# A change to a kernel

A Trainium2 kernel in Tile. Each change is traced through the code before it is run; then its result is given, and at the end why.

## The inputs

The reference program's inputs, by name, type and shape:

~~~text
L0_attn_x: float32 [2, 2048, 256]
L0_attn_Wq: float32 [256, 256]
L0_attn_Wk: float32 [256, 256]
L0_attn_Wv: float32 [256, 512]
L0_attn_Wg: float32 [256, 512]
L0_attn_Wgk1: float32 [256, 16]
L0_attn_Wgk2: float32 [16, 256]
L0_attn_bgk2: float32 [256]
L0_attn_Wo: float32 [512, 256]
L0_attn_g_norm_weight: float32 [128]
L0_ffn_Wr: float32 [256, 8]
L0_ffn_W1: float32 [8, 256, 384]
L0_ffn_W2: float32 [8, 384, 256]
L0_ffn_W3: float32 [8, 256, 384]
L1_attn_ln_gamma: float32 [256]
L1_attn_ln_beta: float32 [256]
L1_attn_W_in: float32 [256, 1024]
L1_attn_conv_w: float32 [512, 1, 4]
L1_attn_conv_b: float32 [512]
L1_attn_A_log: float32 [16]
L1_attn_B_mat: float32 [16, 512]
L1_attn_C_mat: float32 [512, 16]
L1_attn_D_vec: float32 [512]
L1_attn_Wd: float32 [512, 512]
L1_attn_bd: float32 [512]
L1_attn_W_out: float32 [512, 256]
L1_ffn_Wq: float32 [2048, 256]
L1_ffn_keys: float32 [8, 128, 2, 128]
L1_ffn_W_in: float32 [512, 256]
L1_ffn_W_out: float32 [256, 512]
L1_ffn_in_a: float32 [4096, 256]
L1_ffn_in_b: float32 [4096, 512]
L1_ffn_out_a: float32 [4096, 512]
L1_ffn_out_b: float32 [4096, 256]
L2_attn_W_ret: float32 [256, 256]
L2_attn_b_ret: float32 [256]
L2_attn_ln1_scale: float32 [256]
L2_attn_ln1_bias: float32 [256]
L2_attn_W1: float32 [256, 1024]
L2_attn_b1: float32 [1024]
L2_attn_W2: float32 [1024, 256]
L2_attn_b2: float32 [256]
L2_attn_ln2_scale: float32 [256]
L2_attn_ln2_bias: float32 [256]
L2_ffn_k0: bool [512, 1024]
L2_ffn_k1: bool [1024, 1024]
L2_ffn_k2: bool [1024, 256]
L2_ffn_s0: float32 []
L2_ffn_s1: float32 []
L2_ffn_s2: float32 []
L3_attn_q_proj_weight: float32 [256, 256]
L3_attn_k_proj_weight: float32 [256, 256]
L3_attn_v_proj_weight: float32 [256, 256]
L3_attn_o_proj_weight: float32 [256, 256]
L3_ffn_theta: float32 [256, 256]
L3_ffn_phi: float32 [256, 256]
L3_ffn_theta_noise: float32 [256, 256]
L3_ffn_phi_noise: float32 [256, 256]
~~~

## The kernel

This version passes the check below. Parts that the changes do not touch are left out, as marked.

~~~python
from contextlib import ExitStack
import concourse.bass as bass
import concourse.tile as tile
from concourse import mybir
from concourse._compat import with_exitstack
F32 = mybir.dt.float32
U32 = mybir.dt.uint32
U8 = mybir.dt.uint8
BF16 = mybir.dt.bfloat16
AF = mybir.ActivationFunctionType
ALU = mybir.AluOpType
AX = mybir.AxisListType
P = 128
B, S, D = 2, 2048, 256
T = B * S
NT = T // P
EPS = 1e-5
LEVELS = (64, 32, 16, 8, 4, 2, 1)
# ... lines 19 to 24 stand in the diff
                  ("b_ret", 2), ("b1", 8)):
    PP[_name] = _at
    _at += _n
NPP = _at
ROW = {}
_at = 0
for _name, _n in (("gnw", 128), ("ln1s", 256), ("ln1b", 256), ("b2", 256), ("ln2s", 256),
                  ("ln2b", 256), ("s", 3)):
# ... lines 33 to 40 stand in the diff
    n = len(pairs)
    for i, (lhsT, rhs) in enumerate(pairs):
        nc.tensor.matmul(out, lhsT, rhs, start=(i == 0), stop=(i == n - 1))
def norm(g, pool, src, dst, nt):
    nc = g.nc
    st = pool.tile([P, nt, 6], F32, name="ln_st", tag="ln_st")
    mv = pool.tile([P, nt, 2], F32, name="ln_mv", tag="ln_mv")
    for i in range(nt):
        nc.vector.bn_stats(st[:, i, :], src[:, i, :])
        nc.vector.bn_aggr(mv[:, i, :], st[:, i, :])
    rs = pool.tile([P, nt], F32, name="ln_rs", tag="ln_rs")
    nc.scalar.activation(rs, mv[:, :, 1], AF.Sqrt, bias=g.eps)
    nc.vector.reciprocal(rs, rs)
    for i in range(nt):
        nc.vector.tensor_scalar(dst[:, i, :], src[:, i, :], mv[:, i, 0:1], rs[:, i : i + 1],
                                ALU.subtract, ALU.mult)
def turn(g, src, dst, nt, scale=None, bias=None):
    nc = g.nc
    for c in range(2):
        ps = g.psum()
        for i in range(nt):
            nc.tensor.transpose(ps[:, i * P : (i + 1) * P], src[:, i, c * P : (c + 1) * P], g.ident)
        if scale is not None:
            nc.vector.tensor_scalar(dst[:, c, :], ps[:, : nt * P], scale[:, c : c + 1],
                                    bias[:, c : c + 1], ALU.mult, ALU.add)
        elif c == 0:
            nc.scalar.copy(dst[:, c, :], ps[:, : nt * P])
        else:
            nc.vector.tensor_copy(dst[:, c, :], ps[:, : nt * P])
def wload(g, name, cols, src):
# ... lines 71 to 322 stand in the diff
    nt = TB // P
    with ExitStack() as es:
        wp = es.enter_context(tc.tile_pool(name="l1a", bufs=1))
        wk = es.enter_context(tc.tile_pool(name="l1b", bufs=1))
        bt = wp.tile([P, 4, 16], F32, name="bt")
        nc.sync.dma_start(bt, a["l1_bt"])
        ct = wp.tile([16, 512], F32, name="ct")
        nc.sync.dma_start(ct, a["l1_ct"])
        na = wp.tile([16, 1], F32, name="na")
        nc.sync.dma_start(na, a["l1_alog"])
        nc.scalar.activation(na, na, AF.Exp)
        nc.vector.tensor_scalar(na, na, -1.0, None, ALU.mult)
        inv = wp.tile([P, 16], F32, name="inv")
        nc.vector.memset(inv, 1.0 / 512)
        wi = wload(g, "l1_wi", 2048, a["l1_wi"]).rearrange("p (k n) -> p k n", k=2)
        wd = wload(g, "l1_wd", 2048, a["l1_wd"]).rearrange("p (k n) -> p k n", k=4)
        wc = wload(g, "l1_wc", 2048, a["l1_wc"])
        wout = wc[:, 0:1024].rearrange("p (k n) -> p k n", k=4)
        fwi = wc[:, 1024:2048].rearrange("p (k n) -> p k n", k=2)
        wq = [wload(g, f"l1_wq{p}", 2048, a["l1_wq"][p]).rearrange("p (k n) -> p k n", k=2) for p in range(2)]
        keys = wload(g, "l1_keys", 2048, a["l1_keys"]).rearrange("p (m n) -> p m n", m=16)
        fwo = wload(g, "l1_fwo", 1024, a["l1_fwo"])[:, :1024].rearrange("p (k n) -> p k n", k=4)
# ... lines 345 to 347 left out
        for b in range(B):
            prev_xr = prev_hs = None
            for blk in range(S // TB):
                tok = b * S + blk * TB
                ti = tok // P
                xb = g.x[:, ti : ti + nt, :]
                xt = g.xT[:, :, tok : tok + TB]
                xn = wk.tile([P, nt, D], F32, name="xn1", tag="xn1", bufs=2)
# ... lines 356 to 379 left out
                xs = wk.tile([P, 4, TB], F32, name="xs", tag="xs")
# ... lines 381 to 389 left out
                la = wk.tile([P, 4, TB], F32, name="la1", tag="la1")
                for m2 in range(2):
                    ps = g.psum()
                    for i in range(2):
# ... lines 394 to 396 left out
                        nc.scalar.activation(la[:, m, :], ps[:, i * TB : (i + 1) * TB], AF.Abs,
                                             bias=pcol("bd", m))
# ... lines 399 to 407 left out
                pd = g.psum()
# ... lines 409 to 425 left out
                        nc.vector.scalar_tensor_tensor(xs[:, m, :], xs[:, m, :], pcol("D", m),
                                                       ps[:, i * TB : (i + 1) * TB], ALU.mult, ALU.add)
# ... lines 428 to 436 left out
def layer1_ffn(g, a, wk, xn, xt, xb, wq, keys, fwi, fwo, nt, TB):
# ... lines 438 to 441 left out
        ps = g.psum()
# ... lines 443 to 448 left out
        ps = g.psum()
# ... lines 450 to 464 left out
    for j in range(nt):
# ... lines 466 to 471 left out
        for h in range(8):
            G = wk.tile([P, 768], F32, name="G1", tag="G1", bufs=5)
# ... lines 474 to 479 left out
        ps = g.psum()
# ... lines 481 to 488 left out
        for h in range(8):
            G = wk.tile([P, 768], F32, name="G1", tag="G1", bufs=5)
# ... lines 491 to 495 left out
def layer2_attn(g, tc, a):
    nc = g.nc
    TB = 512
    nt = 4
    def row(name):
# ... lines 501 to 503 left out
    with ExitStack() as es:
        wk = es.enter_context(tc.tile_pool(name="l2a", bufs=1))
        wr = wload(g, "l2_wr", 512, a["l2_wr"])[:, :512].rearrange("p (k n) -> p k n", k=2)
        w1 = wload(g, "l2_w1", 2048, a["l2_w1"]).rearrange("p (k n) -> p k n", k=2)
        w2 = wload(g, "l2_w2", 2048, a["l2_w2"]).rearrange("p (k n) -> p k n", k=8)
# ... lines 509 to 565 left out
    TB = 512
    with ExitStack() as es:
        wk = es.enter_context(tc.tile_pool(name="l2b", bufs=1))
# ... lines 569 to 581 left out
        w1 = [wsl[k // 2][:, (k % 2) * 1024 : (k % 2 + 1) * 1024] for k in range(8)]
        w2 = wsl[4].rearrange("p (k n) -> p k n", k=8)
# ... lines 584 to 615 left out
    th = pool.tile([P, 4, 512], F32, name="th")
# ... lines 617 to 631 left out
def layer3_ffn(g, tc, a):
    nc = g.nc
    with ExitStack() as es:
        wk = es.enter_context(tc.tile_pool(name="l3f", bufs=2))
        cs = wk.tile([P, 2, 512], F32, name="cs", bufs=1)
        with tc.tile_pool(name="l3p", bufs=1) as pw:
# ... lines 638 to 653 left out
def layer3_attn(g, tc, a, out):
    nc = g.nc
    NQ = S // P
    with ExitStack() as es:
        wk = es.enter_context(tc.tile_pool(name="l3a", bufs=2))
# ... lines 659 to 662 left out
        wo = g.w3b[:, 1024:2048].rearrange("p (h n) -> p h n", h=4)
        sel = g.cst[:, CST["sel"] : CST["sel"] + P]
        one16 = g.cst[:, CST["one16"] : CST["one16"] + 1]
# ... lines 666 to 668 left out
        nc.vector.tensor_copy(mkb, g.cst[:, CST["maskq"] : CST["maskq"] + P])
# ... lines 670 to 686 left out
        def project(n8):
            G = Group()
# ... lines 689 to 693 left out
            def qk(n, w, k, st):
                def go():
                    dst = G.kT if w else G.qT
                    if k == 0:
                        st["ps"] = v_tile()
                    c = w * 512 + G.hg * P
                    nc.tensor.matmul(st["ps"], wqk[:, k, c : c + P],
                                     g.xT[:, k, G.b * S + n * 512 : G.b * S + (n + 1) * 512],
                                     start=(k == 0), stop=(k == 1))
                    if k == 1:
                        nc.scalar.activation(dst[:, n * 512 : (n + 1) * 512], st["ps"], AF.Identity,
                                             bias=one16 if w else 0.0)
# ... lines 706 to 710 left out
                        st["ps"] = v_tile()
# ... lines 712 to 728 left out
        def greatest(G, fill):
# ... lines 730 to 732 left out
            for qi in range(NQ):
                nk = (qi + 1) * P
                for ch in range((nk + 511) // 512):
# ... lines 736 to 738 left out
                    two = [s_tile(), s_tile()]
# ... lines 740 to 757 left out
        def fold(G, mp, n):
            mn = mns[n % 2]
            st = {}
            def one():
                nc.vector.tensor_reduce(mn.rearrange("p t (j e) -> p t j e", e=32)[:, :, :, 16],
                                        mp[:, 4 * n : 4 * n + 4], AX.X, ALU.min)
            def two():
                st["ps"] = v_tile()
                for i in range(4):
                    nc.tensor.transpose(st["ps"][:, i * P : (i + 1) * P], mn[:, i, :], g.ident)
            def three():
                qv = G.qT[:, n * 512 : (n + 1) * 512]
                nc.vector.tensor_tensor(qv, qv, st["ps"], ALU.add)
# ... lines 771 to 775 left out
        def divide(G, qb, av, out_pieces, direct):
# ... lines 777 to 780 left out
                st["ps"] = v_tile()
# ... lines 782 to 786 left out
            def prod(i2):
                def go():
                    ps = v_tile()
                    for i in range(2):
                        ii = 2 * i2 + i
# ... lines 792 to 804 left out
        def exponentials(G, late, direct):
# ... lines 806 to 810 left out
            for qb, kt, first, last in units:
                c0 = max(0, kt - 4 * qb) * P
                two = [s_tile(), s_tile()]
# ... lines 814 to 841 left out
        with tc.manual_schedule():
# ... lines 843 to 846 left out
            for n8 in range(8):
# ... lines 848 to 854 left out
                G = nxt
# ... lines 856 to 858 left out
def four_layers(ctx: ExitStack, tc: tile.TileContext, a, out):
    nc = tc.nc
    g = Ctx()
    g.nc = nc
    keep = ctx.enter_context(tc.tile_pool(name="keep", bufs=1))
    g.cst = keep.tile([P, NCST], F32, name="cst")
    nc.sync.dma_start(g.cst, a["cst"])
    g.ident = g.cst[:, 0:P]
    g.x = keep.tile([P, NT, D], F32, name="x")
    g.xT = keep.tile([P, 2, T], F32, name="xT")
    xin = a["x"].rearrange("b (n p) d -> p (b n) d", p=P)
    for n in range(8):
        nc.scalar.dma_start(g.x[:, 4 * n : 4 * n + 4, :], xin[:, 4 * n : 4 * n + 4, :])
    g.rows = keep.tile([P, NROW], F32, name="rows")
    nc.scalar.dma_start(g.rows, a["rows"].to_broadcast([P, NROW]))
    g.pp = keep.tile([P, NPP], F32, name="pp")
    nc.scalar.dma_start(g.pp, a["pp"])
    g.eps = keep.tile([P, 1], F32, name="eps")
# ... lines 877 to 887 stand in the diff
        w3 = ctx.enter_context(tc.tile_pool(name="w3", bufs=1))
        g.w3a = w3.tile([P, 2048], F32, name="w3a")
        nc.sync.dma_start(g.w3a, a["l3_wqk"])
        g.w3b = w3.tile([P, 2048], F32, name="w3b")
        nc.sync.dma_start(g.w3b, a["l3_wvo"])
        layer3_ffn(g, tc, a)
    layer3_attn(g, tc, a, out.rearrange("b (n p) d -> p (b n) d", p=P))
def _layout(v):
    import numpy as np
    def km(w):
        k, n = w.shape
        return np.ascontiguousarray(w.reshape(k // P, P, n).transpose(1, 0, 2).reshape(P, -1))
    def cat(*ws):
        return np.concatenate(ws, axis=1)
    def pc(x):
        return x.reshape(-1, P).T
    def heads(w):
        o = np.zeros((w.shape[0], 16, 32), w.dtype)
        o[:, :, :16] = w.reshape(w.shape[0], 16, 16)
        return o.reshape(w.shape[0], 512)
    f = np.float32
    i = np.arange(P)
# ... lines 910 to 919 stand in the diff
        cst8[:, n * 64 : (n + 1) * 64] = (i[:, None] // (2 * m) == c[None, :] // m) & (i[:, None] % (2 * m) < m)
    cst8[:, 7 * 64 :] = np.eye(P, dtype=bool)
    d = {"x": v["L0_attn_x"], "cst": cst, "cst8": cst8}
    d["l0_wA"] = km(cat(v["L0_attn_Wq"], v["L0_attn_Wk"], v["L0_attn_Wv"]))
    d["l0_wB"] = cat(km(v["L0_attn_Wg"]), km(v["L0_attn_Wo"]))
# ... lines 925 to 932 stand in the diff
    d["l1_bt"] = km(v["L1_attn_B_mat"].T).reshape(P, 4, 16)
    d["l1_ct"] = v["L1_attn_C_mat"].T
    d["l1_alog"] = v["L1_attn_A_log"].reshape(16, 1)
    wq = v["L1_ffn_Wq"].T
    d["l1_wq"] = np.stack([km(wq[:, :1024]), km(wq[:, 1024:])])
    d["l1_keys"] = v["L1_ffn_keys"].transpose(3, 2, 0, 1).reshape(P, -1)
    d["l1_fwo"] = km(v["L1_ffn_W_out"].T)
    d["tab_in"] = cat(v["L1_ffn_in_a"], v["L1_ffn_in_b"])
    d["tab_out"] = cat(v["L1_ffn_out_a"], v["L1_ffn_out_b"])
    d["l2_wr"] = km(v["L2_attn_W_ret"])
    d["l2_w1"] = km(v["L2_attn_W1"])
    d["l2_w2"] = km(v["L2_attn_W2"])
    k0, k1, k2 = (v[f"L2_ffn_k{n}"] for n in range(3))
    d["l2_k0"] = np.stack([km(k0[:256]), km(k0[256:])], axis=1)
    d["l2_k12"] = np.stack([km(k1[256 * q : 256 * (q + 1)]) for q in range(4)] + [km(k2)])
    d["l3_wqk"] = km(cat(heads(v["L3_attn_q_proj_weight"].T), heads(v["L3_attn_k_proj_weight"].T)))
    d["l3_wvo"] = cat(km(heads(v["L3_attn_v_proj_weight"].T)), km(heads(v["L3_attn_o_proj_weight"]).T))
    d["l3_th"] = np.stack([km(v["L3_ffn_" + n]) for n in ("theta", "theta_noise", "phi", "phi_noise")], axis=1)
    d["pp"] = cat(pc(v["L1_attn_ln_gamma"]), pc(v["L1_attn_ln_beta"]),
# ... lines 952 to 954 left out
    d["rows"] = np.concatenate(
        [v["L0_attn_g_norm_weight"], v["L2_attn_ln1_scale"], v["L2_attn_ln1_bias"], v["L2_attn_b2"],
         v["L2_attn_ln2_scale"], v["L2_attn_ln2_bias"]]
        + [np.reshape(v[f"L2_ffn_s{n}"], (1,)) for n in range(3)])[None]
# ... lines 959 to 975 left out
~~~

## The check

Each version is built for the chip and then run in the instruction-level simulator with its race detector on. The run must end, and the outputs must be finite and agree with the reference within bounds. A version can fail by a data race, a semaphore race, a deadlock, NaN or inf, wrong values, a read of memory that it has not written, or a refusal by the build. The simulator fills memory that was never written with NaN and refuses most reads of bytes that still belong to an earlier tile. Tile gives a tile its slot at its first write; tiles of one tag take their slots in the order in which the code first writes them, while other ready work may be reordered; a deadlock over slots is found when the kernel is built.

## Change 1, to the kernel above

~~~diff
--- before.py
+++ after.py
@@ -19,6 +19,9 @@
 NEG = -1e30
 TINY = 2.0 ** -116
 SLOT = 2048
+TB0 = 256
+MB = 256
+NBLK = 2 * T // MB + 7
 PP = {}
 _at = 0
 for _name, _n in (("gamma", 2), ("beta", 2), ("conv_w", 16), ("conv_b", 4), ("D", 4), ("bd", 4),
@@ -33,8 +36,9 @@
     ROW[_name] = _at
     _at += _n
 NROW = _at
-CST = {"ident": 0, "maskq": 128, "maskk": 256, "sel": 384, "one16": 512, "iota8": 513}
-NCST = 521
+CST = {"ident": 0, "maskq": 128, "tri": 256, "sel": 384, "one16": 512, "iota8": 513, "iotab": 521,
+       "iotap": 560}
+NCST = 561
 class Ctx:
     pass
 def mm(nc, out, pairs):
@@ -71,252 +75,345 @@
     t = g.w.tile([P, SLOT], F32, name=name, tag="w")
     g.nc.sync.dma_start(t[:, :cols], src)
     return t
-def layer0_attn(g, tc, a):
-    nc = g.nc
-    TB = 256
-    nch = TB // P
+def layer0(g, tc, a):
+    nc = g.nc
+    xgd = tc.dram_tile([NBLK * MB, D], F32, name="xgd")
+    yd = tc.dram_tile([NBLK * MB, D], F32, name="yd")
     with ExitStack() as es:
-        wp = es.enter_context(tc.tile_pool(name="gla1", bufs=1))
-        wk = es.enter_context(tc.tile_pool(name="gla2", bufs=2))
-        wA = wload(g, "l0_wA", 2048, a["l0_wA"]).rearrange("p (k n) -> p k n", k=2)
-        wB = wload(g, "l0_wB", 2048, a["l0_wB"])
-        wg = wB[:, 0:1024].rearrange("p (k n) -> p k n", k=2)
-        wo = wB[:, 1024:2048].rearrange("p (h n) -> p h n", h=4)
-        gk1 = wp.tile([P, 2, 16], F32, name="gk1")
-        nc.sync.dma_start(gk1, a["l0_gk1"])
-        gk2 = wp.tile([17, 256], F32, name="gk2")
-        nc.sync.dma_start(gk2, a["l0_gk2"])
-        lm = wp.tile([P, 7 * 64 + P], U8, name="lm")
-        nc.sync.dma_start(lm, a["cst8"])
-        cm = wp.tile([P, 2 * TB], F32, name="cm")
-        nc.vector.memset(cm, 1.0)
-        nc.vector.memset(cm.rearrange("p (n m) -> p n m", m=P)[:, :, 0:1], 0.0)
-        gnw = g.rows[:, ROW["gnw"] : ROW["gnw"] + P]
-        ATs = []
-        for i in range(2):
-            t = wp.tile([P, 2, 2 * nch, P], F32, name=f"AT{i}")
-            nc.gpsimd.memset(t, 0.0)
-            ATs.append(t)
-        for b in range(B):
-            St = wk.tile([P, 2, P], F32, name="St", tag="St", bufs=4)
-            nc.vector.memset(St, 0.0)
-            for blk in range(S // TB):
-                tok = b * S + blk * TB
-                ti = tok // P
-                AT = ATs[blk % 2]
-                xt = g.xT[:, :, tok : tok + TB]
-                if blk % 2 == 0:
-                    first_norm(g, wk, ti)
-                qT = wk.tile([P, 2, TB], F32, name="qT", tag="qT")
-                kT = wk.tile([P, 2, TB], F32, name="kT", tag="kT")
-                for dst, off in ((qT, 0), (kT, 256)):
-                    ps = g.psum()
-                    for c in range(2):
-                        mm(nc, ps[:, c * TB : (c + 1) * TB],
-                           [(wA[:, k, off + c * P : off + (c + 1) * P], xt[:, k, :]) for k in range(2)])
-                    if off == 0:
-                        nc.scalar.activation(dst.rearrange("p c n -> p (c n)"), ps, AF.Copy, scale=0.125)
-                    else:
-                        nc.vector.tensor_copy(dst.rearrange("p c n -> p (c n)"), ps)
-                v = wp.tile([P, nch, 512], F32, name="v", tag="v", bufs=1)
-                sg = wp.tile([P, nch, 512], F32, name="sg", tag="sg", bufs=1)
-                for i in range(nch):
-                    ps = g.psum()
-                    mm(nc, ps, [(xt[:, k, i * P : (i + 1) * P], wA[:, k, 512:1024]) for k in range(2)])
-                    nc.vector.tensor_copy(v[:, i, :], ps)
-                    ps = g.psum()
-                    mm(nc, ps, [(xt[:, k, i * P : (i + 1) * P], wg[:, k, :]) for k in range(2)])
-                    nc.scalar.activation(sg[:, i, :], ps, AF.Silu)
-                sg3 = sg.rearrange("p i (h d) -> p (i h) d", d=P)
-                nc.gpsimd.tensor_tensor(sg3, sg3, gnw.unsqueeze(1).to_broadcast([P, 4 * nch, P]), ALU.mult)
-                ps = g.psum()
-                mm(nc, ps[0:16, 0:TB], [(gk1[:, k, :], xt[:, k, :]) for k in range(2)])
-                z1 = wk.tile([17, TB], F32, name="z1", tag="z1")
-                nc.gpsimd.memset(z1, 1.0)
-                nc.vector.tensor_copy(z1[0:16, :], ps[0:16, 0:TB])
-                pz = g.psum()
-                for c in range(2):
-                    mm(nc, pz[:, c * TB : (c + 1) * TB], [(gk2[:, c * P : (c + 1) * P], z1)])
-                la = wk.tile([P, 2 * TB], F32, name="la", tag="la", bufs=1)
-                nc.scalar.activation(la, pz, AF.Abs)
-                nc.scalar.activation(la, la, AF.Exp, scale=-1.0)
-                lr = wk.tile([P, 2 * TB], F32, name="lr", tag="E")
-                nc.vector.tensor_scalar(lr, la, 1.0, 1.0, ALU.add, ALU.subtract)
-                nc.gpsimd.tensor_tensor(lr, la, lr, ALU.subtract)
-                nc.scalar.activation(la, la, AF.Ln, bias=g.one)
-                nc.gpsimd.tensor_tensor(la, la, lr, ALU.add)
-                nc.vector.scalar_tensor_tensor(la, pz, 0.0, la, ALU.min, ALU.subtract)
-                G = wk.tile([P, 2 * TB], F32, name="G", tag="G")
-                nc.vector.tensor_tensor_scan(G, cm, la, 0.0, ALU.mult, ALU.add)
-                eG = wk.tile([P, 2, TB], F32, name="eG", tag="eG")
-                nc.scalar.activation(eG.rearrange("p c n -> p (c n)"), G, AF.Exp, scale=1.0 / 16)
-                qh = wk.tile([P, 2, TB], F32, name="qh", tag="qh")
-                nc.vector.tensor_tensor(qh, qT, eG, ALU.mult)
-                kh = wk.tile([P, 2, TB], F32, name="kh", tag="kh", bufs=1)
-                kh3 = kh.rearrange("p c (i m) -> p (c i) m", m=P)
-                G3 = G.rearrange("p (n m) -> p n m", m=P)
-                nc.vector.tensor_tensor(kh3, G3[:, :, P - 1 : P].to_broadcast([P, 2 * nch, P]), G3, ALU.subtract)
-                nc.scalar.activation(kh, kh, AF.Exp, scale=1.0 / 16)
-                nc.gpsimd.tensor_tensor(kh, kh, kT, ALU.mult)
-                ps = g.psum()
-                for c in range(2):
-                    for i in range(nch):
-                        n = c * nch + i
-                        nc.tensor.transpose(ps[:, n * P : (n + 1) * P], kh[:, c, i * P : (i + 1) * P], g.ident)
-                ks = wk.tile([P, 2, nch, P], F32, name="ks", tag="ks", bufs=1)
-                nc.scalar.copy(ks.rearrange("p c i d -> p (c i d)"), ps)
-                pd = g.psum()
-                for c in range(2):
-                    for i in range(nch):
-                        n = c * nch + i
-                        for r in range(2):
-                            nc.tensor.matmul(pd[r * 64 : (r + 1) * 64, n * P : (n + 1) * P],
-                                             ks[:, c, i, r * 64 : (r + 1) * 64],
-                                             v[:, i, (2 * c + r) * P : (2 * c + r + 1) * P],
-                                             start=True, stop=True)
-                states = [St]
-                for i in range(nch):
-                    Sn = wk.tile([P, 2, P], F32, name="St", tag="St", bufs=4)
-                    for c in range(2):
-                        n = c * nch + i
-                        nc.vector.scalar_tensor_tensor(
-                            Sn[:, c, :], St[:, c, :], eG[:, c, (i + 1) * P - 1 : (i + 1) * P],
-                            pd[:, n * P : (n + 1) * P], ALU.mult, ALU.add)
-                    St = Sn
-                    states.append(Sn)
-                for li, m in enumerate(LEVELS):
-                    nb = 2 * TB // (2 * m)
-                    Gv = G.rearrange("p (n t m) -> p n t m", t=2, m=m)
-                    ref = Gv[:, :, 0, m - 1 : m].to_broadcast([P, nb, m])
-                    E = wk.tile([P, 2 * TB], F32, name="E", tag="E")
-                    Ev = E.rearrange("p (n t m) -> p n t m", t=2, m=m)
-                    nc.vector.tensor_tensor(Ev[:, :, 0, :], ref, Gv[:, :, 0, :], ALU.subtract)
-                    nc.vector.tensor_tensor(Ev[:, :, 1, :], Gv[:, :, 1, :], ref, ALU.subtract)
-                    nc.scalar.activation(E, E, AF.Exp, scale=1.0 / 16)
-                    qt = wk.tile([P, TB], F32, name="qt", tag="qt")
-                    qv = qT.rearrange("p c n -> p (c n)").rearrange("p (n t m) -> p n t m", t=2, m=m)
-                    nc.vector.tensor_tensor(qt.rearrange("p (n m) -> p n m", m=m), qv[:, :, 1, :],
-                                            Ev[:, :, 1, :], ALU.mult)
-                    nc.gpsimd.tensor_tensor(E, E, kT.rearrange("p c n -> p (c n)"), ALU.mult)
-                    for r in range(2):
-                        ps = g.psum()
-                        for n in range(2 * nch):
-                            nc.tensor.matmul(ps[:, n * 64 : (n + 1) * 64],
-                                             E[r * 64 : (r + 1) * 64, n * P : (n + 1) * P],
-                                             qt[r * 64 : (r + 1) * 64, n * 64 : (n + 1) * 64],
-                                             start=True, stop=True)
-                        nc.vector.copy_predicated(
-                            AT[:, r].rearrange("p e (n t m) -> p e n t m", t=2, m=m)[:, :, :, 1, :],
-                            lm[:, li * 64 : (li + 1) * 64].unsqueeze(1).to_broadcast([P, 2 * nch, 64])
-                            .rearrange("p e (n m) -> p e n m", m=m),
-                            ps[:, : 2 * nch * 64].rearrange("p (e n m) -> p e n m", e=2 * nch, m=m))
-                for r in range(2):
-                    ps = g.psum()
-                    for c in range(2):
-                        for i in range(nch):
-                            n = c * nch + i
-                            nc.tensor.matmul(ps[:, n * P : (n + 1) * P],
-                                             kT[r * 64 : (r + 1) * 64, c, i * P : (i + 1) * P],
-                                             qT[r * 64 : (r + 1) * 64, c, i * P : (i + 1) * P],
-                                             start=True, stop=True)
-                    nc.vector.copy_predicated(
-                        AT[:, r], lm[:, 7 * 64 :].unsqueeze(1).to_broadcast([P, 2 * nch, P]),
-                        ps.rearrange("p (e m) -> p e m", m=P))
-                o = wk.tile([P, nch, 4, P], F32, name="o", tag="o", bufs=1)
-                for i in range(nch):
-                    for r in range(2):
-                        ps = g.psum()
-                        for c in range(2):
-                            h = 2 * c + r
-                            nc.tensor.matmul(ps[:, c * P : (c + 1) * P], AT[:, r, c * nch + i, :],
-                                             v[:, i, h * P : (h + 1) * P], start=True, stop=False)
-                            nc.tensor.matmul(ps[:, c * P : (c + 1) * P],
-                                             qh[r * 64 : (r + 1) * 64, c, i * P : (i + 1) * P],
-                                             states[i][r * 64 : (r + 1) * 64, c, :], start=False, stop=True)
-                        nc.scalar.copy(o[:, i].rearrange("p (c r) d -> p c r d", r=2)[:, :, r, :],
-                                       ps[:, : 2 * P].rearrange("p (c d) -> p c d", c=2))
-                o3 = o.rearrange("p i h d -> p (i h) d")
-                sq = wk.tile([P, 4 * nch, P], F32, name="sq", tag="sq", bufs=1)
-                nc.gpsimd.tensor_tensor(sq, o3, o3, ALU.mult)
-                rr = wk.tile([P, 4 * nch], F32, name="rr", tag="rr")
-                nc.vector.tensor_reduce(rr, sq, AX.X, ALU.add)
-                nc.scalar.activation(rr, rr, AF.Sqrt, bias=g.eps, scale=1.0 / P)
-                nc.vector.reciprocal(rr, rr)
-                nc.vector.tensor_tensor(o3, o3, rr.unsqueeze(2).to_broadcast([P, 4 * nch, P]), ALU.mult)
-                nc.gpsimd.tensor_tensor(o3, o3, sg3, ALU.mult)
-                py = g.psum()
-                for i in range(nch):
-                    ps = g.psum()
-                    for h in range(4):
-                        nc.tensor.transpose(ps[:, h * P : (h + 1) * P], o[:, i, h, :], g.ident)
-                    oT = wk.tile([P, 4, P], F32, name="oT", tag="oT")
-                    nc.scalar.copy(oT.rearrange("p h t -> p (h t)"), ps)
-                    mm(nc, py[:, i * D : (i + 1) * D], [(oT[:, h, :], wo[:, h, :]) for h in range(4)])
-                xs = g.x[:, ti : ti + nch, :].rearrange("p i d -> p (i d)")
-                nc.vector.tensor_tensor(xs, xs, py, ALU.add)
-def first_norm(g, pool, ti):
-    xn = pool.tile([P, 4, D], F32, name="xn0", tag="xn0", bufs=1)
-    norm(g, pool, g.x[:, ti : ti + 4, :], xn, 4)
-    turn(g, xn, g.xT[:, :, ti * P : (ti + 4) * P], 4)
-def layer0_moe(g, tc, a):
-    nc = g.nc
-    TB = 512
-    NB = T // TB
-    with ExitStack() as es:
-        wp = es.enter_context(tc.tile_pool(name="moe1", bufs=1))
-        wk = es.enter_context(tc.tile_pool(name="moe2", bufs=2))
-        wr = wp.tile([P, 2, 8], F32, name="wr")
+        pg = es.enter_context(tc.tile_pool(name="pg", bufs=5, space=bass.MemoryType.PSUM))
+        pe = es.enter_context(tc.tile_pool(name="pe", bufs=3, space=bass.MemoryType.PSUM))
+        g.psum = lambda: pg.tile([P, 512], F32, name="ps_g", tag="m")
+        g.psum2 = lambda: pe.tile([P, 512], F32, name="ps_e", tag="m")
+        rt = es.enter_context(tc.tile_pool(name="route", bufs=1, side="right"))
+        r = route(g, tc, a, rt, xgd)
+        with ExitStack() as es2:
+            att = Attn0(g, es2, tc, a)
+            mo = es.enter_context(tc.tile_pool(name="moe", bufs=2, side="right", reuse_waits="tile"))
+            done = 0
+            for n in range(S // TB0):
+                for b in range(B):
+                    att.block(b, n)
+                    step = 2 * n + b + 1
+                    while done < (step - 2) * NBLK / 14:
+                        expert_block(g, a, mo, r, done, xgd, yd)
+                        done += 1
+        yw = es.enter_context(tc.tile_pool(name="mix", bufs=6, reuse_waits="tile"))
+        for t in range(NT):
+            for j in range(2):
+                y = yw.tile([P, D], F32, name="yg", tag="yg")
+                nc.gpsimd.indirect_dma_start(y, None, yd, bass.IndirectOffsetOnAxis(ap=r.pos[:, j, t : t + 1], axis=0))
+                nc.vector.scalar_tensor_tensor(g.x[:, t, :], y, r.wt[j][:, t : t + 1], g.x[:, t, :],
+                                               ALU.mult, ALU.add)
+def route(g, tc, a, rt, xgd):
+    nc = g.nc
+    r = Ctx()
+    r.pos = rt.tile([P, 2, NT], U32, name="pos")
+    r.wi = rt.tile([P, NBLK], U32, name="wi")
+    r.wt = [rt.tile([P, NT], F32, name=f"wt{j}") for j in range(2)]
+    cst = g.cst
+    with tc.tile_pool(name="route2", bufs=1, side="right") as wk:
+        wr = wk.tile([P, 2, 8], F32, name="wr")
         nc.sync.dma_start(wr, a["l0_wr"])
-        top = wp.tile([P, NT, 8], F32, name="top")
-        idx = wp.tile([P, NT, 8], U32, name="idx")
-        for n in range(NB):
-            ps = g.psum()
+        zero = wk.tile([P, 6 * D], F32, name="zero")
+        nc.gpsimd.memset(zero, 0.0)
+        rows = xgd.rearrange("(p q r) d -> p q (r d)", p=P, r=6)
+        for q in range(NBLK * MB // P // 6):
+            nc.sync.dma_start(rows[:, q, :], zero)
+        xn = wk.tile([P, NT, D], F32, name="xn0")
+        top = wk.tile([P, NT, 8], F32, name="top")
+        idx = wk.tile([P, NT, 8], U32, name="idx")
+        for n in range(NT // 4):
+            t4 = slice(4 * n, 4 * n + 4)
+            norm(g, wk, g.x[:, t4, :], xn[:, t4, :], 4)
+            turn(g, xn[:, t4, :], g.xT[:, :, n * 512 : (n + 1) * 512], 4)
+            ps = g.psum2()
             for i in range(4):
                 mm(nc, ps[:, i * 8 : (i + 1) * 8],
                    [(g.xT[:, k, (4 * n + i) * P : (4 * n + i + 1) * P], wr[:, k, :]) for k in range(2)])
             for i in range(4):
                 nc.vector.max(top[:, 4 * n + i, :], ps[:, i * 8 : (i + 1) * 8])
                 nc.vector.max_index(idx[:, 4 * n + i, :], top[:, 4 * n + i, :], ps[:, i * 8 : (i + 1) * 8])
-        e = wp.tile([P, NT], F32, name="e")
+        e = r.wt[1]
         nc.vector.tensor_tensor(e, top[:, :, 1], top[:, :, 0], ALU.subtract)
         nc.scalar.activation(e, e, AF.Exp)
-        w1 = wp.tile([P, NT], F32, name="w1")
-        nc.vector.tensor_scalar(w1, e, 1.0, None, ALU.add)
-        nc.vector.reciprocal(w1, w1)
-        nc.vector.tensor_tensor(e, e, w1, ALU.mult)
-        fi = wp.tile([P, NT, 2], F32, name="fi")
-        nc.vector.tensor_copy(fi, idx[:, :, 0:2])
-        iota = g.cst[:, CST["iota8"] : CST["iota8"] + 8].unsqueeze(1).to_broadcast([P, NT, 8])
-        comb = wp.tile([P, NT, 8], F32, name="comb")
-        c2 = wp.tile([P, NT, 8], F32, name="c2")
-        for t, j, wt in ((comb, 0, w1), (c2, 1, e)):
-            nc.vector.tensor_tensor(t, iota, fi[:, :, j : j + 1].to_broadcast([P, NT, 8]), ALU.is_equal)
-            nc.vector.tensor_tensor(t, t, wt.unsqueeze(2).to_broadcast([P, NT, 8]), ALU.mult)
-        nc.vector.tensor_tensor(comb, comb, c2, ALU.add)
-        for ex in range(8):
-            w13 = wload(g, f"w13_{ex}", 1536, a["l0_w13"][ex])[:, :1536].rearrange("p (k n) -> p k n", k=2)
-            w2 = wload(g, f"w2_{ex}", 768, a["l0_w2"][ex])[:, :768].rearrange("p (k n) -> p k n", k=3)
-            for n in range(NB):
-                xt = g.xT[:, :, n * TB : (n + 1) * TB]
-                act = wk.tile([P, 3, TB], F32, name="act", tag="act")
-                for c in range(3):
-                    ph = g.psum()
-                    mm(nc, ph, [(w13[:, k, c * P : (c + 1) * P], xt[:, k, :]) for k in range(2)])
-                    pg = g.psum()
-                    mm(nc, pg, [(w13[:, k, 384 + c * P : 384 + (c + 1) * P], xt[:, k, :]) for k in range(2)])
-                    nc.scalar.activation(act[:, c, :], ph, AF.Silu)
-                    nc.vector.tensor_tensor(act[:, c, :], act[:, c, :], pg, ALU.mult)
-                for i2 in range(2):
-                    py = g.psum()
-                    for i in range(2):
-                        ii = 2 * i2 + i
-                        mm(nc, py[:, i * D : (i + 1) * D],
-                           [(act[:, c, ii * P : (ii + 1) * P], w2[:, c, :]) for c in range(3)])
-                    for i in range(2):
-                        ii = 4 * n + 2 * i2 + i
-                        nc.vector.scalar_tensor_tensor(g.x[:, ii, :], py[:, i * D : (i + 1) * D],
-                                                       comb[:, ii, ex : ex + 1], g.x[:, ii, :],
-                                                       ALU.mult, ALU.add)
+        nc.vector.tensor_scalar(r.wt[0], e, 1.0, None, ALU.add)
+        nc.vector.reciprocal(r.wt[0], r.wt[0])
+        nc.vector.tensor_tensor(e, e, r.wt[0], ALU.mult)
+        fi = wk.tile([P, 2, NT], F32, name="fi")
+        nc.vector.tensor_copy(fi, idx[:, :, 0:2].rearrange("p t j -> p j t"))
+        iota = cst[:, CST["iota8"] : CST["iota8"] + 8].unsqueeze(2).to_broadcast([P, 8, NT])
+        oh = [wk.tile([P, 8, NT], F32, name=f"oh{j}") for j in range(3)]
+        for j in range(2):
+            nc.vector.tensor_tensor(oh[j], iota, fi[:, j : j + 1, :].to_broadcast([P, 8, NT]), ALU.is_equal)
+        nc.vector.tensor_tensor(oh[2], oh[0], oh[1], ALU.add)
+        one = wk.tile([P, P], F32, name="ones")
+        nc.gpsimd.memset(one, 1.0)
+        ps = g.psum2()
+        o2 = oh[2].rearrange("p e t -> p (e t)")
+        nc.tensor.matmul(ps[:, 0:256], cst[:, CST["tri"] : CST["tri"] + P], o2, start=True, stop=True)
+        nc.tensor.matmul(ps[:, 256:512], one, o2, start=True, stop=True)
+        keepon = wk.tile([P, 8, NT], F32, name="keepon")
+        nc.gpsimd.memset(keepon, 1.0)
+        nc.gpsimd.memset(keepon[:, :, 0:1], 0.0)
+        inc = wk.tile([P, 8, NT], F32, name="inc")
+        nc.vector.tensor_tensor_scan(inc.rearrange("p e t -> p (e t)"), keepon.rearrange("p e t -> p (e t)"),
+                                     ps[:, 256:512], 0.0, ALU.mult, ALU.add)
+        nb = wk.tile([P, 8], F32, name="nb")
+        nc.vector.tensor_scalar(nb, inc[:, :, NT - 1], 1.0 / MB, 0.5 - 0.5 / MB, ALU.mult, ALU.add)
+        nc.vector.tensor_scalar(nb, nb, 8388608.0, None, ALU.add)
+        nc.vector.tensor_scalar(nb, nb, 8388608.0, None, ALU.subtract)
+        end = wk.tile([P, 8], F32, name="end")
+        nc.vector.tensor_tensor_scan(end, one[:, 0:8], nb, 0.0, ALU.mult, ALU.add)
+        nc.vector.tensor_tensor(nb, end, nb, ALU.subtract)
+        incf = inc.rearrange("p e t -> p (e t)")
+        nc.vector.tensor_tensor(incf, incf, ps[:, 256:512], ALU.subtract)
+        nc.vector.tensor_tensor(incf, incf, ps[:, 0:256], ALU.add)
+        nc.vector.scalar_tensor_tensor(inc, nb.unsqueeze(2).to_broadcast([P, 8, NT]), float(MB), inc,
+                                       ALU.mult, ALU.add)
+        pf = wk.tile([P, 2, NT], F32, name="pf")
+        for j in range(2):
+            nc.vector.tensor_tensor(oh[j], oh[j], inc, ALU.mult)
+            nc.vector.tensor_reduce(pf[:, j, :], oh[j].rearrange("p e t -> p t e"), AX.X, ALU.add)
+        nc.vector.tensor_copy(r.pos, pf)
+        for t in range(NT):
+            for j in range(2):
+                ins = nc.gpsimd.indirect_dma_start(xgd, bass.IndirectOffsetOnAxis(ap=r.pos[:, j, t : t + 1], axis=0),
+                                                   xn[:, t, :], None)
+                if t or j:
+                    tc.declare_no_dep(ins.ins, group="deal", reason="no two tokens share a row")
+                tc.add_to_no_dep_group("deal", ins.ins)
+        cmp = wk.tile([P, NBLK, 8], F32, name="cmp")
+        blk = cst[:, CST["iotab"] : CST["iotab"] + NBLK]
+        nc.vector.tensor_tensor(cmp, end.unsqueeze(1).to_broadcast([P, NBLK, 8]),
+                                blk.unsqueeze(2).to_broadcast([P, NBLK, 8]), ALU.is_le)
+        be = wk.tile([P, NBLK], F32, name="be")
+        nc.vector.tensor_reduce(be, cmp, AX.X, ALU.add)
+        nc.vector.tensor_scalar(be, be, 7.0, float(P), ALU.min, ALU.mult)
+        nc.vector.tensor_scalar(r.wi, be, cst[:, CST["iotap"] : CST["iotap"] + 1], None, ALU.add)
+    return r
+def expert_block(g, a, mo, r, n, xgd, yd):
+    nc = g.nc
+    W = mo.tile([P, 2304], F32, name="we", tag="we")
+    nc.gpsimd.indirect_dma_start(W, None, a["l0_w"], bass.IndirectOffsetOnAxis(ap=r.wi[:, n : n + 1], axis=0))
+    w13 = W[:, 0:1536].rearrange("p (k n) -> p k n", k=2)
+    w2 = W[:, 1536:2304].rearrange("p (k n) -> p k n", k=3)
+    xg = mo.tile([P, 2, D], F32, name="xg", tag="xg")
+    rows = slice(n * MB, (n + 1) * MB)
+    nc.sync.dma_start(xg, xgd[rows, :].rearrange("(i p) d -> p i d", p=P))
+    xt = mo.tile([P, 2, MB], F32, name="xgT", tag="xgT")
+    ps = g.psum2()
+    for k in range(2):
+        for i in range(2):
+            nc.tensor.transpose(ps[:, (2 * k + i) * P : (2 * k + i + 1) * P], xg[:, i, k * P : (k + 1) * P], g.ident)
+    nc.scalar.copy(xt.rearrange("p k n -> p (k n)"), ps)
+    act = mo.tile([P, 3, MB], F32, name="act", tag="act")
+    for c in range(3):
+        ps = g.psum2()
+        h, u = ps[:, 0:MB], ps[:, MB : 2 * MB]
+        mm(nc, h, [(w13[:, k, c * P : (c + 1) * P], xt[:, k, :]) for k in range(2)])
+        mm(nc, u, [(w13[:, k, 384 + c * P : 384 + (c + 1) * P], xt[:, k, :]) for k in range(2)])
+        th = mo.tile([P, MB], F32, name="th", tag="th")
+        nc.scalar.activation(th, h, AF.Tanh, scale=0.5)
+        nc.vector.scalar_tensor_tensor(th, th, 1.0, h, ALU.add, ALU.mult)
+        nc.vector.scalar_tensor_tensor(act[:, c, :], th, 0.5, u, ALU.mult, ALU.mult)
+    ps = g.psum2()
+    for i in range(2):
+        mm(nc, ps[:, i * D : (i + 1) * D], [(act[:, c, i * P : (i + 1) * P], w2[:, c, :]) for c in range(3)])
+    y = mo.tile([P, 2, D], F32, name="ye", tag="ye")
+    nc.scalar.copy(y.rearrange("p i d -> p (i d)"), ps)
+    nc.sync.dma_start(yd[rows, :].rearrange("(i p) d -> p i d", p=P), y)
+class Attn0:
+    def __init__(self, g, es, tc, a):
+        nc = g.nc
+        self.g, self.nch = g, TB0 // P
+        wp = self.wp = es.enter_context(tc.tile_pool(name="gla1", bufs=1))
+        self.wk = es.enter_context(tc.tile_pool(name="gla2", bufs=2))
+        wA = wp.tile([P, 2048], F32, name="l0_wA")
+        nc.sync.dma_start(wA, a["l0_wA"])
+        self.wA = wA.rearrange("p (k n) -> p k n", k=2)
+        wB = wp.tile([P, 2048], F32, name="l0_wB")
+        nc.sync.dma_start(wB, a["l0_wB"])
+        self.wg = wB[:, 0:1024].rearrange("p (k n) -> p k n", k=2)
+        self.wo = wB[:, 1024:2048].rearrange("p (h n) -> p h n", h=4)
+        self.gk1 = wp.tile([P, 2, 16], F32, name="gk1")
+        nc.sync.dma_start(self.gk1, a["l0_gk1"])
+        self.gk2 = wp.tile([17, 256], F32, name="gk2")
+        nc.sync.dma_start(self.gk2, a["l0_gk2"])
+        self.lm = wp.tile([P, 7 * 64 + P], U8, name="lm")
+        nc.sync.dma_start(self.lm, a["cst8"])
+        self.cm = wp.tile([P, 2 * TB0], F32, name="cm")
+        nc.vector.memset(self.cm, 1.0)
+        nc.vector.memset(self.cm.rearrange("p (n m) -> p n m", m=P)[:, :, 0:1], 0.0)
+        self.ATs = []
+        for i in range(2):
+            t = wp.tile([P, 2, 2 * self.nch, P], F32, name=f"AT{i}")
+            nc.gpsimd.memset(t, 0.0)
+            self.ATs.append(t)
+        self.St = [None, None]
+    def block(self, b, blk):
+        g, nch, wk, wA, wg, wo, lm, TB = self.g, self.nch, self.wk, self.wA, self.wg, self.wo, self.lm, TB0
+        nc = g.nc
+        gnw = g.rows[:, ROW["gnw"] : ROW["gnw"] + P]
+        if blk == 0:
+            self.St[b] = wk.tile([P, 2, P], F32, name="St", tag="St", bufs=5)
+            nc.gpsimd.memset(self.St[b], 0.0)
+        St = self.St[b]
+        tok = b * S + blk * TB
+        ti = tok // P
+        AT = self.ATs[b]
+        xt = g.xT[:, :, tok : tok + TB]
+        qT = wk.tile([P, 2, TB], F32, name="qT", tag="qT")
+        kT = wk.tile([P, 2, TB], F32, name="kT", tag="kT")
+        for dst, off in ((qT, 0), (kT, 256)):
+            ps = g.psum()
+            for c in range(2):
+                mm(nc, ps[:, c * TB : (c + 1) * TB],
+                   [(wA[:, k, off + c * P : off + (c + 1) * P], xt[:, k, :]) for k in range(2)])
+            nc.scalar.activation(dst.rearrange("p c n -> p (c n)"), ps, AF.Copy, scale=1.0 if off else 0.125)
+        v = wk.tile([P, nch, 512], F32, name="v", tag="v")
+        sg = wk.tile([P, nch, 512], F32, name="sg", tag="sg")
+        for i in range(nch):
+            ps = g.psum()
+            mm(nc, ps, [(xt[:, k, i * P : (i + 1) * P], wA[:, k, 512:1024]) for k in range(2)])
+            nc.scalar.copy(v[:, i, :], ps)
+            ps = g.psum()
+            mm(nc, ps, [(xt[:, k, i * P : (i + 1) * P], wg[:, k, :]) for k in range(2)])
+            nc.scalar.activation(sg[:, i, :], ps, AF.Tanh, scale=0.5)
+            nc.vector.scalar_tensor_tensor(sg[:, i, :], sg[:, i, :], 1.0, ps, ALU.add, ALU.mult)
+        sg3 = sg.rearrange("p i (h d) -> p (i h) d", d=P)
+        nc.gpsimd.tensor_tensor(sg3, sg3, gnw.unsqueeze(1).to_broadcast([P, 4 * nch, P]), ALU.mult)
+        ps = g.psum()
+        mm(nc, ps[0:16, 0:TB], [(self.gk1[:, k, :], xt[:, k, :]) for k in range(2)])
+        z1 = wk.tile([17, TB], F32, name="z1", tag="z1")
+        nc.gpsimd.memset(z1, 1.0)
+        nc.vector.tensor_copy(z1[0:16, :], ps[0:16, 0:TB])
+        pz = g.psum()
+        for c in range(2):
+            mm(nc, pz[:, c * TB : (c + 1) * TB], [(self.gk2[:, c * P : (c + 1) * P], z1)])
+        la = wk.tile([P, 2 * TB], F32, name="la", tag="la", bufs=1)
+        nc.scalar.activation(la, pz, AF.Abs)
+        nc.scalar.activation(la, la, AF.Exp, scale=-1.0)
+        lr = wk.tile([P, 2 * TB], F32, name="lr", tag="E")
+        nc.vector.tensor_scalar(lr, la, 1.0, 1.0, ALU.add, ALU.subtract)
+        nc.gpsimd.tensor_tensor(lr, la, lr, ALU.subtract)
+        nc.scalar.activation(la, la, AF.Ln, bias=g.one)
+        nc.gpsimd.tensor_tensor(la, la, lr, ALU.add)
+        nc.vector.scalar_tensor_tensor(la, pz, 0.0, la, ALU.min, ALU.subtract)
+        G = wk.tile([P, 2 * TB], F32, name="G", tag="G")
+        nc.vector.tensor_tensor_scan(G, self.cm, la, 0.0, ALU.mult, ALU.add)
+        eG = wk.tile([P, 2, TB], F32, name="eG", tag="eG")
+        nc.scalar.activation(eG.rearrange("p c n -> p (c n)"), G, AF.Exp, scale=1.0 / 16)
+        qh = wk.tile([P, 2, TB], F32, name="qh", tag="qh")
+        nc.vector.tensor_tensor(qh, qT, eG, ALU.mult)
+        kh = wk.tile([P, 2, TB], F32, name="kh", tag="kh", bufs=1)
+        kh3 = kh.rearrange("p c (i m) -> p (c i) m", m=P)
+        G3 = G.rearrange("p (n m) -> p n m", m=P)
+        nc.vector.tensor_tensor(kh3, G3[:, :, P - 1 : P].to_broadcast([P, 2 * nch, P]), G3, ALU.subtract)
+        nc.scalar.activation(kh, kh, AF.Exp, scale=1.0 / 16)
+        nc.gpsimd.tensor_tensor(kh, kh, kT, ALU.mult)
+        ps = g.psum()
+        for c in range(2):
+            for i in range(nch):
+                n = c * nch + i
+                nc.tensor.transpose(ps[:, n * P : (n + 1) * P], kh[:, c, i * P : (i + 1) * P], g.ident)
+        ks = wk.tile([P, 2, nch, P], F32, name="ks", tag="ks", bufs=1)
+        nc.scalar.copy(ks.rearrange("p c i d -> p (c i d)"), ps)
+        pd = g.psum()
+        for c in range(2):
+            for i in range(nch):
+                n = c * nch + i
+                for r in range(2):
+                    nc.tensor.matmul(pd[r * 64 : (r + 1) * 64, n * P : (n + 1) * P],
+                                     ks[:, c, i, r * 64 : (r + 1) * 64],
+                                     v[:, i, (2 * c + r) * P : (2 * c + r + 1) * P],
+                                     start=True, stop=True)
+        states = [St]
+        for i in range(nch):
+            Sn = wk.tile([P, 2, P], F32, name="St", tag="St", bufs=5)
+            for c in range(2):
+                n = c * nch + i
+                nc.vector.scalar_tensor_tensor(
+                    Sn[:, c, :], St[:, c, :], eG[:, c, (i + 1) * P - 1 : (i + 1) * P],
+                    pd[:, n * P : (n + 1) * P], ALU.mult, ALU.add)
+            St = Sn
+            states.append(Sn)
+        self.St[b] = St
+        for li, m in enumerate(LEVELS):
+            nb = 2 * TB // (2 * m)
+            Gv = G.rearrange("p (n t m) -> p n t m", t=2, m=m)
+            ref = Gv[:, :, 0, m - 1 : m].to_broadcast([P, nb, m])
+            E = wk.tile([P, 2 * TB], F32, name="E", tag="E")
+            Ev = E.rearrange("p (n t m) -> p n t m", t=2, m=m)
+            nc.vector.tensor_tensor(Ev[:, :, 0, :], ref, Gv[:, :, 0, :], ALU.subtract)
+            nc.vector.tensor_tensor(Ev[:, :, 1, :], Gv[:, :, 1, :], ref, ALU.subtract)
+            nc.scalar.activation(E, E, AF.Exp, scale=1.0 / 16)
+            qt = wk.tile([P, TB], F32, name="qt", tag="qt")
+            qv = qT.rearrange("p c n -> p (c n)").rearrange("p (n t m) -> p n t m", t=2, m=m)
+            nc.vector.tensor_tensor(qt.rearrange("p (n m) -> p n m", m=m), qv[:, :, 1, :],
+                                    Ev[:, :, 1, :], ALU.mult)
+            nc.gpsimd.tensor_tensor(E, E, kT.rearrange("p c n -> p (c n)"), ALU.mult)
+            two = [g.psum(), g.psum()]
+            for n in range(2 * nch):
+                for r in range(2):
+                    nc.tensor.matmul(two[r][:, n * 64 : (n + 1) * 64],
+                                     E[r * 64 : (r + 1) * 64, n * P : (n + 1) * P],
+                                     qt[r * 64 : (r + 1) * 64, n * 64 : (n + 1) * 64],
+                                     start=True, stop=True)
+            for r in range(2):
+                nc.vector.copy_predicated(
+                    AT[:, r].rearrange("p e (n t m) -> p e n t m", t=2, m=m)[:, :, :, 1, :],
+                    lm[:, li * 64 : (li + 1) * 64].unsqueeze(1).to_broadcast([P, 2 * nch, 64])
+                    .rearrange("p e (n m) -> p e n m", m=m),
+                    two[r][:, : 2 * nch * 64].rearrange("p (e n m) -> p e n m", e=2 * nch, m=m))
+        two = [g.psum(), g.psum()]
+        for c in range(2):
+            for i in range(nch):
+                n = c * nch + i
+                for r in range(2):
+                    nc.tensor.matmul(two[r][:, n * P : (n + 1) * P],
+                                     kT[r * 64 : (r + 1) * 64, c, i * P : (i + 1) * P],
+                                     qT[r * 64 : (r + 1) * 64, c, i * P : (i + 1) * P],
+                                     start=True, stop=True)
+        for r in range(2):
+            nc.vector.copy_predicated(
+                AT[:, r], lm[:, 7 * 64 :].unsqueeze(1).to_broadcast([P, 2 * nch, P]),
+                two[r].rearrange("p (e m) -> p e m", m=P))
+        o = wk.tile([P, nch, 4, P], F32, name="o", tag="o", bufs=1)
+        two = [g.psum(), g.psum()]
+        for i in range(nch):
+            for c in range(2):
+                for r in range(2):
+                    h = 2 * c + r
+                    n = 2 * i + c
+                    nc.tensor.matmul(two[r][:, n * P : (n + 1) * P], AT[:, r, c * nch + i, :],
+                                     v[:, i, h * P : (h + 1) * P], start=True, stop=False)
+                for r in range(2):
+                    n = 2 * i + c
+                    nc.tensor.matmul(two[r][:, n * P : (n + 1) * P],
+                                     qh[r * 64 : (r + 1) * 64, c, i * P : (i + 1) * P],
+                                     states[i][r * 64 : (r + 1) * 64, c, :], start=False, stop=True)
+        for r in range(2):
+            nc.scalar.copy(o.rearrange("p i (c r) d -> p (i c) r d", r=2)[:, :, r, :],
+                           two[r].rearrange("p (n d) -> p n d", d=P))
+        o3 = o.rearrange("p i h d -> p (i h) d")
+        sq = wk.tile([P, 4 * nch, P], F32, name="sq", tag="sq", bufs=1)
+        nc.gpsimd.tensor_tensor(sq, o3, o3, ALU.mult)
+        rr = wk.tile([P, 4 * nch], F32, name="rr", tag="rr")
+        nc.vector.tensor_reduce(rr, sq, AX.X, ALU.add)
+        nc.scalar.activation(rr, rr, AF.Sqrt, bias=g.eps4, scale=4.0 / P)
+        nc.vector.reciprocal(rr, rr)
+        nc.vector.tensor_tensor(o3, o3, rr.unsqueeze(2).to_broadcast([P, 4 * nch, P]), ALU.mult)
+        nc.gpsimd.tensor_tensor(o3, o3, sg3, ALU.mult)
+        py = g.psum()
+        for i in range(nch):
+            ps = g.psum()
+            for h in range(4):
+                nc.tensor.transpose(ps[:, h * P : (h + 1) * P], o[:, i, h, :], g.ident)
+            oT = wk.tile([P, 4, P], F32, name="oT", tag="oT")
+            nc.scalar.copy(oT.rearrange("p h t -> p (h t)"), ps)
+            mm(nc, py[:, i * D : (i + 1) * D], [(oT[:, h, :], wo[:, h, :]) for h in range(4)])
+        xs = g.x[:, ti : ti + nch, :].rearrange("p i d -> p (i d)")
+        nc.vector.tensor_tensor(xs, xs, py, ALU.add)
 def layer1(g, tc, a):
     nc = g.nc
     TB = 256
@@ -877,11 +974,12 @@
     nc.vector.memset(g.eps, EPS)
     g.one = keep.tile([P, 1], F32, name="one")
     nc.vector.memset(g.one, 1.0)
+    g.eps4 = keep.tile([P, 1], F32, name="eps4")
+    nc.vector.memset(g.eps4, 4 * EPS)
+    layer0(g, tc, a)
     with tc.tile_pool(name="pm", bufs=8, space=bass.MemoryType.PSUM) as pm:
         g.psum = lambda: pm.tile([P, 512], F32, name="ps_m", tag="m")
         with tc.tile_pool(name="w", bufs=7) as g.w:
-            layer0_attn(g, tc, a)
-            layer0_moe(g, tc, a)
             layer1(g, tc, a)
             layer2_attn(g, tc, a)
             layer2_ffn(g, tc, a)
@@ -910,10 +1008,12 @@
     cst = np.zeros((P, NCST), f)
     cst[:, 0:128] = np.eye(P, dtype=f)
     cst[:, 128:256] = np.where(i[None, :] > i[:, None], f(NEG), f(0))
-    cst[:, 256:384] = np.where(i[:, None] > i[None, :], f(NEG), f(0))
+    cst[:, 256:384] = i[:, None] < i[None, :]
     cst[:, 384:512] = i[:, None] == 32 * (i[None, :] // 32) + 16
     cst[:, 512] = i % 32 == 16
     cst[:, 513:521] = np.arange(8)
+    cst[:, 521:560] = np.arange(39)
+    cst[:, 560] = i
     cst8 = np.zeros((P, 7 * 64 + P), bool)
     for n, m in enumerate(LEVELS):
         c = np.arange(64)
@@ -925,8 +1025,8 @@
     d["l0_gk1"] = km(v["L0_attn_Wgk1"]).reshape(P, 2, 16)
     d["l0_gk2"] = np.concatenate([v["L0_attn_Wgk2"], v["L0_attn_bgk2"][None]], axis=0)
     d["l0_wr"] = km(v["L0_ffn_Wr"]).reshape(P, 2, 8)
-    d["l0_w13"] = np.stack([km(cat(v["L0_ffn_W1"][e], v["L0_ffn_W3"][e])) for e in range(8)])
-    d["l0_w2"] = np.stack([km(v["L0_ffn_W2"][e]) for e in range(8)])
+    d["l0_w"] = np.concatenate([cat(km(cat(v["L0_ffn_W1"][e], v["L0_ffn_W3"][e])), km(v["L0_ffn_W2"][e]))
+                                for e in range(8)], axis=0)
     d["l1_wi"] = km(v["L1_attn_W_in"])
     d["l1_wd"] = km(v["L1_attn_Wd"])
     d["l1_wc"] = cat(km(v["L1_attn_W_out"]), km(v["L1_ffn_W_in"].T))
~~~

### Trace

1. Hunks in order.
- Constants: TB0=256, MB=256, NBLK=2*4096/256+7=39.
- CST: `maskk` gives way to `tri` at 256; adds `iotab` 521 and `iotap` 560; NCST=561.
- Layer 0: `layer0_attn`, `first_norm` and `layer0_moe` become `layer0`, `route`, `expert_block` and `Attn0`. It touches DRAM tiles `xgd`, `yd`; PSUM pools `pg` (5) and `pe` (3); SBUF pools `route`, `route2`, `moe` on the right and `gla1`, `gla2`, `mix`.
- Caller: adds `eps4`; `layer0` runs before pool `pm` opens.
- `_layout`: `tri`, two iotas, and one `l0_w` for `l0_w13` and `l0_w2`.

2. Constants. `iotab` covers 521..559, 39 values, and `iotap` is column 560, so 561 columns suffice. Is `maskk` still read? Printed layer 3 lines name `maskq`, `sel` and `one16`; other lines are left out, and the verdict does not rest on them.

3. Does the MoE input stay the same? The old MoE read `g.xT`, written by `first_norm` before the block's attention addition to `g.x`. `route` norms all of `g.x` before `Attn0` exists and writes all eight 512-column pieces of `xT`. The meaning is unchanged.

4. Zero fill of `xgd`. There are 39*256=9984 rows, and 9984/128/6=13. The view is p=128, q=13, r=6, and `zero` holds 1536 floats, matching (r d). All rows are written, including padding.

5. Routing arithmetic. `oh[j]` marks expert j of each token. `tri[k,m]=k<m` as lhsT gives an exclusive count over partitions, and `one` gives the tile total. The two matmuls share a bank at columns 0:256 and 256:512, each with start and stop. The Trainium skill (PSUM page) says the first-matmul flag clears bits, not data, so the first result survives.
The scan restarts at t=0 where `keepon` is 0. `inc[:, :, 31]` is the expert total. Block count is rounding of c/256+0.5-1/512: c=0 gives 0.498, 0; c=256 gives 1.498, 1; c=257 gives 1.502+, 2. That is ceil. `end` is inclusive and `end - nb` is the start. Position is start*256 + inclusive - tile total + prefix, unique per (token, expert). The sum of ceilings is at most floor((8192+8*255)/256)=39, so no row passes 9983.

6. Weights and indices. The gates are 1/(1+e) and e/(1+e), as before. `cmp` counts experts with end <= block; times 128 plus p gives a row of `l0_w`, 1024 rows of 1536+768=2304 floats. `min 7` bounds unused blocks to row 1023. `r.wi` and `r.pos` are written as U32 by VectorE in SBUF before any gather.

7. Scatters. There are 64 indirect DMAs on gpsimd, and all after the first carry `declare_no_dep(... group="deal")`. Does anything else drop out? The rows are disjoint by step 5, so no index repeats. The first scatter keeps its wait on the zero writes. The reader `nc.sync.dma_start(xg, xgd[rows, :]...)` is outside the group, so its edges are not declared away. Whether the tracker keeps all 64 as writers is builder behaviour; the Trainium skill does not say. Queue order alone would not complete them. This remains the main risk, not a shown fault.

8. Expert schedule. step runs 1..16. At 1 and 2 no block is issued. At step 3 the bound is 39/14=2.79, so three are issued. At 9 it is 19.5, so 20 in total. At 16 it is 39.0, so 39. All of `yd` is written before the `mix` gathers, which read whole rows through `r.pos`; the data dependence through `yd` orders them.

9. `expert_block` data. Transpose (2k+i) puts feature half k and token half i at column (2k+i)*128, matching `xt[:, k, i*128:]`. silu(h)=0.5*h*(1+tanh(h/2)): the two operations give (th+1)*h and then *0.5*u. Each has one PSUM tensor input. h and u share a bank, but h's two-matmul group closes before u's start. One `pe` tile is live at a time per chain, against three slots.

10. Attention algebra. `sg` is now 2*silu. `rr` is 1/sqrt(4*mean+4*EPS), half the old factor, so the product is the same. `eps4` is written before `layer0(g, tc, a)`. For `o`, n=2i+c; strides i=512 and c=256 merge, so `(i c)` is legal, and `[:, :, r, :]` is head 2c+r.

11. PE row tiles. `two[0]` receives rows 0..63 and `two[1]` rows 64..127 in the level loops, in separate banks, so the two row tiles of one level do not share one. In the output loop, bank r gets a full-array start matmul, then the K=64 accumulation of the same n; the other bank's start between them clears only its own bits. The next n starts after that group closes.

12. State tiles, five slots, two chains. Block(0,0) writes tiles 1..3, block(1,0) 4..6, block(0,1) 7 and 8. At tile 8 the needed ones are 3, 6, 7 and 8. Does tile 8 wait for ever? Tiles 4 and 5 become free after block(1,0). Even were slot 3 required, output matmuls read `states[0]` and `states[1]`, never `states[2]`, so no true cycle exists. `pg` holds at most `pd` plus pairs, within five, and `py` is first written after the first transpose tile.

13. AT. `ATs[b]` alternates per batch rather than per block. The predicates write the same positions each time and the rest stays zero from the memset, so reuse is sound.

14. SBUF bytes at the peak. keep: 2272+65536+5664+192+96=73760. gla1: 16384+128+1024+576+2048+8192=28352. gla2: St 5120, qT and kT 8192, v and sg 16384, z1 2048, la 2048, E, G, eG and qh 16384, kh and ks 4096, qt 2048, o and sq 8192, rr 64, oT 4096 = 68672. route: 256+160+256=672. moe: 18432+4096+4096+6144+2048+4096=38912. Total 210368 against about 208 KiB; about 2,400 remain. `route2`, about 49 KB, closes earlier. PSUM is 5+3=8 banks, closed before `pm` asks for eight.

15. Pool nesting. Right side: `route`, `route2` opened and closed, then `moe`. Left: `keep`, `gla1`, `gla2` closed, then `mix`. Each side is a stack. Reuse of the `xn` region must wait for the scatters reading it; those are recorded accessors.

16. Weighing. Arithmetic, bounds, slots and space close. The riskiest new access is the `xgd` read after the `deal` scatters; only scatter-to-scatter edges are declared away, by `tc.declare_no_dep(ins.ins, group="deal", ...)`, and the reader is never in that group. Next come the 2.4 KB margin and an unseen use of `maskk`. The forecast is a pass, with a data race as the main alternative.

Verdict before the run: it passes the check (chance of passing: 75 in 100).

### Result

The version passed the check.

## Why change 1 passed

A near version produced NaN or inf:

~~~text
NonfiniteError: xgd_82 has 64768 nan elements, 98.828125%
~~~

From that version to this one:

~~~diff
--- before.py
+++ after.py
@@ -115,4 +115,9 @@
         wr = wk.tile([P, 2, 8], F32, name="wr")
         nc.sync.dma_start(wr, a["l0_wr"])
+        zero = wk.tile([P, 6 * D], F32, name="zero")
+        nc.gpsimd.memset(zero, 0.0)
+        rows = xgd.rearrange("(p q r) d -> p q (r d)", p=P, r=6)
+        for q in range(NBLK * MB // P // 6):
+            nc.sync.dma_start(rows[:, q, :], zero)
         xn = wk.tile([P, NT, D], F32, name="xn0")
         top = wk.tile([P, NT, 8], F32, name="top")
~~~

`route` deals tokens into blocks of 256 rows, but an expert's count need not be a multiple of 256. The last block of an expert, and any block beyond the experts' ends, has rows that no scatter writes, yet `expert_block` loads all 256 rows through `xgd[rows, :]`. The easiest place to break is therefore the padding of `xgd`.

`nc.gpsimd.memset(zero, 0.0)` and the 13 copies `nc.sync.dma_start(rows[:, q, :], zero)` close it. Each copy covers 128*6 rows, and 13*768 = 9984 = `NBLK * MB`. They precede the scatters in program order, and the first scatter is not exempted from its dependence on them.

The near version differs only by lacking these lines. Its message gives 64768 NaN elements at 98.828125%, so the checked region has 65536 elements, which is 256 rows of 256. The 768 finite ones make three rows: likely a block that received three tokens and 253 rows left as the simulator's NaN fill. The rule that unwritten memory holds NaN comes from the check's description; that NaN in `xgd` fails comes from the message.

Padding rows of `yd` are never gathered, since `r.pos` names only dealt rows. What stale DRAM would do to real rows on a chip was not run.

The trace in hindsight. The forecast was right. Step 4 decided it: 9984/768 = 13 copies, "All rows are written, including padding". It did not say what the padding protects against, and step 16 omits it from the risks, although the near run fails exactly there. The 39-block bound, the 3, 20 and 39 blocks issued, and the 210368 bytes with about 2,400 left all recount. Step 7 left open whether all 64 scatters stay recorded as writers for the `xgd` load; the pass shows no race reported here. Step 15's "recorded accessors" rested on builder behaviour too. Step 2's doubt about an unseen `maskk`, in left-out lines, and step 14's space margin are settled by the passing build.

To carry over. When a change deals rows into fixed-size blocks and later loads whole blocks, count the rows that no scatter fills and find the write that initialises every one of them before the first load.
